# A change to a kernel

A Trainium2 kernel in raw Bass. Each change is traced through the code before it is run; then its result is given, and at the end why.

## The inputs

The reference program's inputs, by name, type and shape:

~~~text
x: float32 [1250, 768]
src: int32 [41250]
dst: int32 [41250]
L0_gnn_W1: float32 [1024, 768]
L0_gnn_att_src1: float32 [8, 128]
L0_gnn_att_dst1: float32 [8, 128]
L0_gnn_b1: float32 [1024]
L0_gnn_W2: float32 [768, 1024]
L0_gnn_att_src2: float32 [1, 768]
L0_gnn_att_dst2: float32 [1, 768]
L0_gnn_b2: float32 [768]
L0_ffn_phi: float32 [4, 1024, 768]
L0_ffn_w1: float32 [4, 768, 384]
L0_ffn_b1: float32 [4, 384]
L0_ffn_w2: float32 [4, 384, 768]
L0_ffn_b2: float32 [4, 768]
~~~

## The kernel

This version passes the check below. Parts that the changes do not touch are left out, as marked.

~~~python
import itertools
import math
import numpy as np
import concourse.bass as bass
from concourse import mybir
F32 = mybir.dt.float32
F16 = mybir.dt.float16
I32 = mybir.dt.int32
ALU = mybir.AluOpType
ACT = mybir.ActivationFunctionType
AX_X = mybir.AxisListType.X
ds = bass.ds
P = 128
N = 1250
NT = -(-N // P)
NP = NT * P
# ... lines 17 to 20 left out
D = 768
KD = D // P
HEADS = 8
C1 = HEADS * P
KC = C1 // P
EXPERTS = 4
SLOTS = 1024
HID = 384
KH = HID // P
ST = EXPERTS * SLOTS // P
STE = SLOTS // P
HALF = N // 2
BANK = 512
# ... lines 34 to 42 left out
STRIP = 32
STRIPS = P // STRIP
NO_NODE = 4095
MASK = 1e30
NONE = 2.0 ** -25
NONE_TIMES = MASK / 17.0
# ... lines 49 to 54 stand in the diff
    ((0, 0, 0, 3),), ((0, 0, 3, 2),), ((0, 0, 5, 3),), ((0, 0, 8, 2),), ((1, 0, 0, 3),), ((1, 0, 3, 4),),
)
S_NORM = 256.0
S_WEIGHT = 1024.0
S_ACT = 32.0
S_PROB = 4096.0
S_COMB = 1.0
S_TURN = 64.0
def at_least(eng, sem, value):
    if not isinstance(value, int) or value > 0:
        eng.wait_ge(sem, value)
def split_product(eng, out, lhs, rhs, first, last):
    (lh, ll), (rh, rl) = lhs, rhs
    eng.matmul(out, lh, rh, start=first, stop=False, skip_group_check=True)
    eng.matmul(out, lh, rl, start=False, stop=False, skip_group_check=True)
    return eng.matmul(out, ll, rh, start=False, stop=last, skip_group_check=True)
# ... lines 71 to 82 left out
        self.end, self.n = nc.sbuf_usable_end, 0
# ... lines 84 to 90 left out
def build(nc, x, edges, w1t, att1, gb1, w2t, att2, gb2, phi, fw1, fb1, fw2, fb2, out):
    mem = Memory(nc)
    taken = []
    def sem(name):
        taken.append(nc.alloc_semaphore(name=name))
        return taken[-1]
# ... lines 97 to 101 left out
    const = constants(nc, mem, sem)
    scratch = {
        "a1": nc.dram_tensor("a1_rows", [HEADS * NT, P], F32).ap(),
        "inv": nc.dram_tensor("inv_rows", [HEADS * len(DST_CHUNKS), BANK], F32).ap(),
        "a2": nc.dram_tensor("a2_rows", [2, NP], F32).ap(),
        "row_max": nc.dram_tensor("row_max_rows", [NT, P], F32).ap(),
        "logits": nc.dram_tensor("logits_t", [ST, P, N], F32).ap(),
        "x1": nc.dram_tensor("x1", [NP, D], F32).ap(),
# ... lines 110 to 114 left out
    mem.at = after_xw - NT * NP * 4
    ln_c = mem("ln_c", [P, NT, NP], F32)
    assert mem.at == after_xw
    mem.at = after_xw - NT * NP * 4
# ... lines 119 to 122 left out
    mem.at = after_xw + 2 * NP * 2
# ... lines 124 to 130 left out
    mem.at = temps
    in_s, in_bias = sem("in_s"), sem("in_bias")
    first_stage(nc, mem, early, sem, const, x, edges, w1t, att1, w2t, att2, gb1, h, nad1, scratch["a1"], s_row1,
                in_s, bias_col, in_bias, v2, ln_c)
    assert early.at <= after_xw
    mem.at = temps
    attend_heads(nc, mem, sem, const, ln_c, h, h1, nad1, s_row1, in_s, bias_col, in_bias, scratch["a1"],
                 scratch["inv"])
    new_part()
    mem.at = after_xw
# ... lines 141 to 144 left out
    mem.at = after_h1
    z = [mem(f"z_{q}", [P, NT, D], F16) for q in ("hi", "lo")]
    in_phi = [sem(f"in_phi{i}") for i in range(2)]
    ph_hi, ph_lo = sem("ph_hi"), sem("ph_lo")
    phf, ph, after_phi = second_layer(nc, mem, sem, const, ln_c, pt, h1t, z, v2, x2t, xw, w2t, fw1, gb2, x,
                                      scratch["a2"], scratch["x1"], phi, in_phi, ph_hi, ph_lo)
# ... lines 151 to 157 stand in the diff
    mem.at = base
# ... lines 159 to 165 stand in the diff
    mem.at = after_top
# ... lines 167 to 173 stand in the diff
    assert mem.at <= end_running
# ... lines 175 to 187 stand in the diff
    picks = mem("picks", [P, EXPERTS, EXPERTS], F32)
    one = mem("one", [P, 1], F32)
    ones = mem("ones", [P, P], F32)
    eps = mem("eps", [P, 1], F32)
    none = mem("none", [P, 1], F32)
    iota = mem("iota", [P, NP], F16)
    zeros = mem("zeros", [P, BANK], F16)
    filled, made = sem("const_filled"), sem("const_made")
    with nc.Block() as block:
        @block.gpsimd
        def _(eng):
            eng.memset(ident[:, :], 0.0).then_inc(filled, 1)
            eng.memset(picks[:, :, :], 0.0).then_inc(filled, 1)
            eng.memset(one[:, :], 1.0).then_inc(made, 1)
            eng.memset(ones[:, :], 1.0).then_inc(made, 1)
            eng.memset(eps[:, :], 1e-5).then_inc(made, 1)
            eng.memset(none[:, :], NONE).then_inc(made, 1)
            eng.memset(zeros[:, :], 0.0).then_inc(made, 1)
            eng.iota(iota[:, :], [[1, NP]], base=0, channel_multiplier=0,
                     allow_small_or_imprecise_dtypes=True).then_inc(made, 1)
            eng.wait_ge(filled, 2)
            eng.affine_select(out=ident[:, :], in_=ident[:, :], compare_op=ALU.not_equal, fill=1.0,
                              base=0, pattern=[[-1, P]], channel_multiplier=1).then_inc(made, 1)
            eng.affine_select(out=picks[:, :, :], in_=picks[:, :, :], compare_op=ALU.not_equal,
                              fill=1.0, base=0, pattern=[[1, EXPERTS], [-1, EXPERTS]],
                              channel_multiplier=0).then_inc(made, 1)
            eng.wait_ge(made, 8)
    return {"ident": ident, "picks": picks, "one": one, "ones": ones, "eps": eps, "none": none, "iota": iota, "zeros": zeros}
def first_stage(nc, mem, early, sem, const, rows, edges, w1t, att1, w2t, att2, bias, h, nad, a_rows, s_row, in_s,
                bias_col, in_bias, v2, ln_c):
    XS, XT, RING, PIECE = 4, 3, 3, 6
# ... lines 219 to 221 left out
    MOST = NT * -(-ET // GROUP)
    assert len(ON_DVE) == PIECES and PIECES % RING == 0
    early_at = early.at
    xs = early("xs", [P, XS, D], F32)
# ... lines 226 to 235 left out
    wt = [mem(f"wt_{q}", [P, KD, C1], F16) for q in ("hi", "lo")]
    after_wt = mem.at
    mem.at = wt_at
# ... lines 239 to 242 left out
    mem.at = after_wt - PIECE * HALF_PADDED * 2 // 32 * 32
# ... lines 244 to 246 left out
    mem.at = after_rows
    number = mem("number", [P, 3, N], F32)
    after_one = mem.at
    mem.at = after_wt
# ... lines 251 to 253 left out
    mem.at = after_one
# ... lines 255 to 258 left out
    dev, inv, rstd = (mem(n, [P, NT], F32) for n in ("dev", "inv", "rstd"))
# ... lines 260 to 273 left out
    mem.at = at_tiles
    minus_dst = mem("minus_dst", [P, ETP], F32)
    assert mem.at <= after_tiles
    mem.at = after_tiles
    tiles = mem("tiles", [P, NT], F16)
    ends = mem("ends", [P, 2 * NT], F32)
    top = mem("top", [2 * NT, 1], F32)
# ... lines 281 to 292 left out
    wt_hi, wt_lo = sem("fs_wt_hi"), sem("fs_wt_lo")
# ... lines 294 to 297 left out
    in_edges, iotas, pads, casts, prep = (
        sem("fs_in_edges"), sem("fs_iotas"), sem("fs_pads"), sem("fs_casts"), sem("fs_prep"))
# ... lines 300 to 376 left out
        def _(eng):
            eng.memset(level[:, :], LEVEL[0]).then_inc(levels, 1)
            eng.memset(minus_level[:, :], -LEVEL[1]).then_inc(levels, 1)
            eng.iota(up[:, :], [[1, ET]], base=1, channel_multiplier=0,
                     allow_small_or_imprecise_dtypes=True).then_inc(iotas, 1)
            eng.iota(down[:, :], [[-1, ET]], base=ET, channel_multiplier=0,
                     allow_small_or_imprecise_dtypes=True).then_inc(iotas, 1)
            eng.iota(tiles[:, :], [[1, NT]], base=0, channel_multiplier=0,
                     allow_small_or_imprecise_dtypes=True).then_inc(iotas, 1)
            eng.wait_ge(iotas, 3)
            eng.wait_ge(levels, 2)
            eng.wait_ge(casts, 7)
            for tile in range(3):
                eng.memset(number[:, tile, :], 0.0).then_inc(cleared, 1)
            eng.wait_ge(cleared, 3)
            eng.memset(number[:, 0, 0:1], 0.0).then_inc(number_ready, 2)
# ... lines 393 to 531 left out
            def finish(j):
                eng.wait_ge(ln_ready, j + 1)
                eng.scalar_tensor_tensor(ln_c[:, j, 0:N], lns[:, j % 2, :], NONE_TIMES, lns[:, j % 2, :],
                                         ALU.mult, ALU.min).then_inc(out_ready, 1)
# ... lines 536 to 689 left out
            def product(t):
                eng.wait_ge(x_lo, t + 1)
                if t >= 2:
                    eng.wait_ge(weighted_ready, t - 1)
                    eng.wait_ge(h_read, t - 1)
                for k in range(KD):
                    if t == 0:
                        eng.wait_ge(wt_lo, k + 1)
                    for c in range(2):
                        cols = slice(c * BANK, (c + 1) * BANK)
                        mm = split_product(eng, h_out(t)[:, cols], [q[:, t % XT, k, :] for q in xt],
                                           [q[:, k, cols] for q in wt], k == 0, k == KD - 1)
                mm.then_inc(h_done, 1)
# ... lines 703 to 755 left out
    STEPS = HEADS * NT
    RING = 3
# ... lines 758 to 760 left out
    top, neg_top, den, scaled, factor = (
        mem(n, [P, STEPS], F32) for n in ("top", "neg_top", "den", "scaled", "factor"))
    inv = mem("inv", [P, 2, BANK], F32)
# ... lines 764 to 767 left out
    pads, bias_ready = sem("at_pads"), sem("at_bias")
    relu_ready, base_ready, q_ready = sem("at_relu"), sem("at_base"), sem("at_q")
    neg_ready, p_ready, p_turned = sem("at_neg"), sem("at_p"), sem("at_pt")
# ... lines 771 to 824 left out
        def _(eng):
            eng.memset(q[:, :, N:NP], 0.0).then_inc(pads, 1)
            for k in range(STEPS):
                head, j = divmod(k, NT)
                eng.wait_ge(in_s, 16 * (head + 1))
                if k >= 2:
                    eng.wait_ge(q_ready, k - 1)
                eng.tensor_tensor(base[:, k % 2, 0:N], s_row[:, head % 2, 0:N], ln_c[:, j, 0:N], ALU.add)\
                   .then_inc(base_ready, 1)
# ... lines 834 to 929 left out
                        eng.tensor_scalar(spread[:, i * P:(i + 1) * P], const["ident"][:, :],
                                          factor[:, head * NT + a + i:head * NT + a + i + 1], None, ALU.mult)\
# ... lines 932 to 969 left out
def second_layer(nc, mem, sem, const, ln_c, pt, h1t, z, v2, x2t, xw, w2t, fw1, bias, x_in, a_rows, x_out, phi,
                 in_phi, ph_hi, ph_lo):
    RING = 4
# ... lines 973 to 979 left out
    mem.at = staged_at
    ew1f = mem("ew1f", [P, 2, W], F32)
    assert mem.at <= after_staged
    mem.at = after_staged
# ... lines 984 to 988 left out
    mem.at = after_soft - 2 * NP * 4
# ... lines 990 to 992 left out
    mem.at = after_staged
# ... lines 994 to 996 left out
    mem.at = after_soft
# ... lines 998 to 1000 left out
    dcol, nad, top, neg_top, den, scaled, factor = (
        mem(n, [P, NT], F32) for n in ("dcol", "nad", "top", "neg_top", "den", "scaled", "factor"))
# ... lines 1003 to 1006 left out
    in_w2 = [sem(f"sl_in_w2_{i}") for i in range(RING)]
# ... lines 1008 to 1010 left out
    nad_ready, relu_ready, base_ready, q_ready, neg_ready, p_ready = (
        sem("sl_nad"), sem("sl_relu"), sem("sl_base"), sem("sl_q"), sem("sl_neg"), sem("sl_p"))
# ... lines 1013 to 1025 left out
    with nc.psum_tensor("sl_a", [P, 3, BANK], F32) as turned3, \
            nc.psum_tensor("sl_b", [P, 5, BANK], F32) as five, nc.Block() as block:
        turned = turned3[:, :, :].rearrange("p b n -> p (b n)")
# ... lines 1029 to 1072 left out
        def _(eng):
            eng.memset(base[0:2, 1, N:NP], 0.0).then_inc(padded, 1)
            for j in range(NT):
                eng.wait_ge(in_s, 16)
                if j >= 2:
                    eng.wait_ge(q_ready, j - 1)
                eng.tensor_tensor(base[:, j % 2, :], s_row[:, :], ln_c[:, j, :], ALU.add)\
                   .then_inc(base_ready, 1)
# ... lines 1081 to 1266 left out
        def _(eng):
# ... lines 1268 to 1308 left out
            def turn_x2(j):
# ... lines 1310 to 1312 left out
                for k in range(KD):
                    mm = eng.transpose(x2_out[:, k * P:(k + 1) * P], normed[:, k * P:(k + 1) * P],
                                       const["ident"][:, :])
                mm.then_inc(x2_turned, 1)
            def inputs(j):
# ... lines 1318 to 1320 left out
                for k in range(KD):
                    if j == 0:
                        eng.wait_ge(ew1_lo, k + 1)
                    for c in range(W // BANK):
                        cols = slice(c * BANK, (c + 1) * BANK)
                        mm = split_product(eng, xw_out(j)[:, cols], [h[:, k, j * P:(j + 1) * P] for h in x2t],
# ... lines 1327 to 1338 left out
def dispatch(nc, mem, sem, const, x2t, xw, phi, fb1, running_max, hid, logits, slots_top, max_rows,
# ... lines 1340 to 1346 left out
    mem.at = after_phi
    neg = mem("neg", [P, 2], F32)
    den = mem("den", [P, 4], F32)
    inv = mem("inv", [P, 2], F32)
    g, g1, g2, th = (mem(n, [P, HID], F32) for n in ("g", "g1", "g2", "th"))
    kept = [sem(f"di_kept{i}") for i in range(2)]
    in_bias, zeroed, max_set, max_ready = (
        sem("di_in_bias"), sem("di_zeroed"), sem("di_max_set"), sem("di_max"))
# ... lines 1355 to 1360 stand in the diff
        sem("di_pt_hi"), sem("di_pt_lo"), sem("di_h"), sem("di_inv"), sem("di_gelu"), sem("di_th"))
    twice, hid_hi, hid_lo = sem("di_twice"), sem("di_hid_hi"), sem("di_hid_lo")
    max_turned, max_col, max_turned2, max_row, row_kept, in_top = (
# ... lines 1364 to 1366 left out
    top = mem("top", [P, 2], F32)
    with (
        nc.psum_tensor("di_l", [P, 3 * BANK], F32) as lp,
        nc.psum_tensor("di_t", [P, 3 * BANK], F32) as tp,
        nc.psum_tensor("di_h", [P, 2, BANK], F32) as hp,
        nc.Block() as block,
    ):
# ... lines 1374 to 1384 left out
        def _(eng):
            eng.dma_start(bias[:, :], fb1.to_broadcast([P, EXPERTS * HID])).then_inc(in_bias, 16)
            def step(s, u):
                w = (u + 1) % 2
                if s == -1:
                    eng.dma_start(phf[:, 1, :, :], phi[1, :, :, :]).then_inc(in_phi[1], 16)
                elif valid(s + 2):
                    eng.wait_ge(ph_lo, s + 1)
                    eng.dma_start(phf[:, u, :, :], phi[ds(s + 2, 1), :, :, :]).then_inc(in_phi[u], 16)
                if valid(s):
                    eng.wait_ge(lg_ready, s + 1)
                    eng.dma_start(logits[ds(s, 1), :, :], lg[:, u, :]).then_inc(kept[u], 16)
                if here(s):
                    at_least(eng, h_done, s)
                    for half, made in enumerate((pn_hi, pn_lo)):
                        eng.wait_ge(made, s + 1)
                        eng.dma_start_transpose(pt[half][:, :, :], pn[half][:, :]).then_inc(in_pt[half], 16)
            for s in range(-1, ST):
                step(s, s % 2)
            eng.wait_ge(l_done, ST)
# ... lines 1405 to 1411 stand in the diff
            eng.wait_ge(row_kept, 16)
            eng.dma_start(slots_top[:, :].rearrange("p (t n) -> p t n", t=NT),
                          max_rows.unsqueeze(0).to_broadcast([P, NT, P])).then_inc(in_top, 16)
            for u in range(2):
# ... lines 1416 to 1427 stand in the diff
                w = (u + 1) % 2
                if logits_end(s):
                    eng.wait_ge(turned_ready, 1)
                    eng.wait_ge(h_done, ST - 1)
                    eng.activation(pt[0][:, :, :].rearrange("p t n -> p (t n)"), tp[:, 0:NP],
                                   ACT.Copy, scale=S_PROB).then_inc(pt_hi, 1)
# ... lines 1434 to 1438 left out
                if logits_end(s):
                    eng.wait_ge(max_turned2, 1)
                    eng.activation(top_row[:, :], lp[0:NT, NP:NP + P], ACT.Copy, bias=-math.log(S_PROB))\
                       .then_inc(max_row, 1)
                if here(s - 2):
                    eng.wait_ge(gel, 4 * (s - 1))
                    at_least(eng, hid_hi, s - 2)
                    eng.activation(th[:, :], g2[:, :], ACT.Tanh, scale=0.7978845608028654)\
# ... lines 1447 to 1453 stand in the diff
                    at_least(eng, max_ready, s - 1)
                    at_least(eng, top_ready, s - 1)
                    at_least(eng, p_ready, s - 1)
                    at_least(eng, kept[u], 16 * ((s - u) // 2))
                    eng.activation(lg[:, u, :], lp[:, 0:N], ACT.Copy, scale=1.0 / (S_NORM * S_WEIGHT))\
                       .then_inc(lg_ready, 1)
                if valid(s):
# ... lines 1461 to 1464 left out
                    eng.activation(p[:, 0:N], lg[:, u, :], ACT.Exp, bias=neg[:, u:u + 1],
                                   accum_out=den[:, u:u + 1]).then_inc(p_ready, 1)
                if here(s):
                    eng.wait_ge(p_ready, s + 1)
                    at_least(eng, in_pt[0], 16 * s)
                    eng.activation(pn[0][:, 0:N], p[:, 0:N], ACT.Copy, scale=S_PROB).then_inc(pn_hi, 1)
            run(eng, step)
        @block.vector
        def _(eng):
            eng.wait_ge(in_bias, 16)
            eng.wait_ge(max_set, 1)
            def step(s, u):
# ... lines 1477 to 1492 left out
                if valid(s - 2):
                    k = s - 2
                    expert = k // STE
# ... lines 1496 to 1500 left out
                if here(s - 2):
                    eng.wait_ge(gel, 4 * k + 1)
                    eng.tensor_tensor(g1[:, :], g[:, :], g[:, :], ALU.mult).then_inc(gel, 1)
# ... lines 1504 to 1507 left out
                    eng.tensor_tensor(g2[:, :], g1[:, :], g[:, :], ALU.mult).then_inc(gel, 1)
                if here(s - 2):
                    k = s - 2
                    eng.wait_ge(th_ready, k + 1)
                    eng.scalar_tensor_tensor(g1[:, :], th[:, :], 1.0, g[:, :], ALU.add, ALU.mult)\
# ... lines 1513 to 1519 stand in the diff
                    at_least(eng, neg_ready, s - 1)
                    eng.tensor_reduce(top[:, u:u + 1], lg[:, u, :], AX_X, ALU.max).then_inc(top_ready, 1)
                    eng.wait_ge(top_ready, s + 1)
                    at_least(eng, p_ready, s - 1)
                    eng.tensor_scalar(neg[:, u:u + 1], top[:, u:u + 1], -1.0, None, ALU.mult)\
# ... lines 1525 to 1528 left out
                if valid(s):
                    eng.wait_ge(p_ready, s + 1)
                    at_least(eng, gel, 4 * (s - 1))
                    eng.reciprocal(inv[:, u:u + 1], den[:, u:u + 1]).then_inc(inv_ready, 1)
                    eng.wait_ge(inv_ready, 2 * s + 1)
                    eng.tensor_scalar(inv[:, u:u + 1], inv[:, u:u + 1], 1.0 / (S_PROB * S_ACT), None,
                                      ALU.mult).then_inc(inv_ready, 1)
# ... lines 1536 to 1545 left out
        def _(eng):
            eng.wait_ge(zeroed, 3)
            def step(s, u):
                w = (u + 1) % 2
                if valid(s):
                    eng.wait_ge(ph_lo, s + 1)
                    at_least(eng, lg_ready, s)
                    for k in range(KD):
                        for a, n in CHUNKS:
                            mm = split_product(eng, lp[:, a:a + n], [q[:, u, k, :] for q in ph],
# ... lines 1556 to 1558 left out
                if logits_end(s):
                    eng.wait_ge(p_ready, ST)
                    for t in range(NT):
                        mm = eng.transpose(tp[:, t * P:(t + 1) * P], p[:, t * P:(t + 1) * P],
                                           const["ident"][:, :])
                    mm.then_inc(turned_ready, 1)
                if logits_end(s):
                    eng.wait_ge(max_ready, ST)
                    eng.wait_ge(lg_ready, ST)
                    for t in range(NT):
                        mm = eng.transpose(lp[:, t * P:(t + 1) * P], running_max[:, t * P:(t + 1) * P],
                                           const["ident"][:, :])
                    mm.then_inc(max_turned, 1)
                if valid(s - 1):
                    expert = (s - 1) // STE
                    if logits_end(s):
                        eng.wait_ge(pt_lo, 1)
                    else:
                        for arrived in in_pt:
                            eng.wait_ge(arrived, 16 * s)
                    at_least(eng, gel, 4 * (s - 3) + 1)
                    for t in range(NT):
                        if logits_end(s) and t == NT // 2:
                            eng.wait_ge(max_col, 1)
                            eng.transpose(lp[0:NT, NP:NP + P], top_col[:, :], const["ident"][:, :])\
                               .then_inc(max_turned2, 1)
                        mm = split_product(eng, hp[:, w, 0:HID], [q[:, t, :] for q in pt],
                                           [q[:, t, ds(expert * HID, HID)] for q in xw],
                                           t == 0, t == NT - 1)
                    mm.then_inc(h_done, 1)
# ... lines 1589 to 1724 stand in the diff
                eng.tensor_tensor(g1[:, :], g[:, :], g[:, :], ALU.mult).then_inc(gel, 1)
                eng.wait_ge(gel, 4 * k + 2)
                eng.tensor_scalar(g1[:, :], g1[:, :], 0.044715, 1.0, ALU.mult, ALU.add).then_inc(gel, 1)
                eng.wait_ge(gel, 4 * k + 3)
                eng.tensor_tensor(g2[:, :], g1[:, :], g[:, :], ALU.mult).then_inc(gel, 1)
            def last_twice():
                eng.wait_ge(th_ready, ST)
# ... lines 1732 to 1808 stand in the diff
            return yp[:, u, :].rearrange("p (c n) -> p c n", c=2)[:, :, 0:G]
        def pairs(x, u):
            return x[:, u, :].rearrange("p (c n) -> p c n", c=2)
        def store(eng, t):
            rows = min(P, N - t * P)
            eng.wait_ge(y_ready, t + 1)
# ... lines 1815 to 1847 stand in the diff
        def _(eng):
            for k in range(K):
                eng.wait_ge(wt_hi, k + 1)
# ... lines 1851 to 1878 stand in the diff
                    for c in range(2):
                        split_product(eng, yp[:, u, c * BANK:c * BANK + G],
                                      [q[:, k, ds(t * P, P)] for q in comb],
                                      [q[:, k, c * G:(c + 1) * G] for q in wt], k == 0, False)
# ... lines 1883 to 1894 stand in the diff
    import concourse.bacc as bacc
    from concourse.bass_utils import run_bass_kernel_spmd
    given = {k.removeprefix("L0_"): np.asarray(v) for k, v in inputs.items()}
    x = np.zeros((NP, D), np.float32)
    x[:N] = given["x"]
# ... lines 1900 to 1922 left out
~~~

## The check

Each version is built for the chip and then run in the instruction-level simulator with its race detector on. The run must end, and the outputs must be finite and agree with the reference within bounds. A version can fail by a data race, a semaphore race, a deadlock, NaN or inf, wrong values, a read of memory that it has not written, or a refusal by the build. The simulator fills memory that was never written with NaN and refuses most reads of bytes that still belong to an earlier tile. The race detector takes semaphore waits and drains, with what follows from them, as order. Queue order serves between TensorE's matmuls and transposes, except in the row-tile case below; on another engine it does not order a compute instruction's write after an earlier compute instruction's read, whatever the distance. It also counts as data races, when nothing orders them, two engines on one PSUM bank and 32-partition quadrant, reads included; two matmuls from different row tiles of one tiling mode into one bank and quadrant; and two Pool instructions in which different Q7 cores both read or both write the same 16 partitions, the cores being counted from each operand's start partition. A wait on an engine's compute instruction covers its earlier compute instructions. Most reads of SBUF or PSUM bytes last written under another tensor's name are refused, padding included.

## Change 1, to the kernel above

~~~diff
--- before.py
+++ after.py
@@ -49,6 +49,7 @@
 TINY = 1e-16
 THIRD = 418
 EARLY_LOADS = 2
+FIRST_HALF = 640
 DST_CHUNKS = ((0, 4), (4, 3), (7, 3))
 PRODUCTS = (
     ((1, 1, 7, 3),), ((2, 1, 0, 3),), ((2, 1, 3, 4),), ((2, 1, 7, 3),),
@@ -151,7 +152,7 @@
     mem.at = temps
     running_max = mem("running_max", [P, NP], F32)
     end_running = mem.at
-    hid = [mem(f"hid_{q}", [P, ST, HID], F16) for q in ("hi", "lo")]
+    hid = [mem("hid_hi", [P, ST, HID + 2], F16), mem("hid_lo", [P, ST, HID], F16)]
     end_hid = mem.at
     slots_top = mem("slots_top", [P, NP], F32)
     after_top = mem.at
@@ -159,7 +160,7 @@
     comb = [mem(f"comb_{q}", [P, EXPERTS * KH, NP], F16) for q in ("hi", "lo")]
     end_comb = mem.at
     assert end_comb == after_xw
-    logits_in = mem("logits_in", [P, STE // 2, 2, HALF], F32)
+    logits_in = mem("logits_in", [P, STE // 2, 2, FIRST_HALF], F32)
     after_logits = mem.at
     assert after_logits <= temps
     in_logits = [sem(f"co_in{i}") for i in range(STE // 2)]
@@ -167,7 +168,8 @@
     last = dispatch(nc, mem, sem, const, x2t, xw, phi, fb1, running_max, hid, scratch["logits"], slots_top,
                     scratch["row_max"], phf, ph, after_phi, in_phi, ph_hi, ph_lo, logits_in, in_logits)
     mem.at = after_top
-    slot_sums = mem("slot_sums", [EXPERTS * STRIPS, NP], F32)
+    sums = mem("sums", [P, NT, EXPERTS], F32)
+    rows = [mem(f"rows_{q}", [P, NT // 2, HID], F16) for q in ("hi", "lo")]
     after_sums = mem.at
     mem.at = after_logits
     wf2 = [mem(f"wf2_{k}", [P, D], F32) for k in range((end_running - mem.at) // (D * 4))]
@@ -175,13 +177,14 @@
     mem.at = after_sums
     in_w2 = sem("in_expert_w2")
     late_at = (nc.sbuf_usable_end - (EXPERTS * KH - len(wf2)) * D * 4) // 64 * 64
-    wf2, sums_dram, sums_kept, pads = combine(nc, mem, sem, slots_top, hid, comb, slot_sums, logits_in, scratch["logits"], wf2, late_at, fw2,
-                  in_w2, in_logits, last)
+    wf2, sum_read, in_comb = combine(nc, mem, sem, slots_top, hid, comb, sums, rows, logits_in, scratch["logits"], wf2,
+                                     late_at, fw2, in_w2, in_logits, last)
     mem.at = end_running
     wt2 = [mem(f"wt2_{q}", [P, EXPERTS * KH, D], F16) for q in ("hi", "lo")]
     assert mem.at <= end_hid
     mem.at = after_sums
-    expert_outputs(nc, mem, sem, comb, slot_sums, sums_dram, sums_kept, pads, wf2, wt2, in_w2, fb2, scratch["x1"], out)
+    expert_outputs(nc, mem, sem, comb, sums, sum_read, in_comb, wf2, wt2, in_w2, fb2, scratch["x1"], out,
+                   const["ident"])
     assert mem.at <= late_at
 def constants(nc, mem, sem):
     ident = mem("ident", [P, P], F32)
@@ -1355,6 +1358,7 @@
     l_done, lg_ready = sem("di_l"), sem("di_lg")
     top_ready, neg_ready, p_ready, turned_ready = (
         sem("di_top"), sem("di_neg"), sem("di_p"), sem("di_turned"))
+    ones_set = sem("di_ones_set")
     pn_hi, pn_lo = sem("di_pn_hi"), sem("di_pn_lo")
     in_pt = [sem(f"di_in_pt_{q}") for q in ("hi", "lo")]
     pt_hi, pt_lo, h_done, inv_ready, gel, th_ready = (
@@ -1405,7 +1409,7 @@
             for u in range(2):
                 eng.wait_ge(kept[u], 16 * (EARLY_LOADS * 2 // 2))
             for i in range(EARLY_LOADS):
-                eng.dma_start(logits_in[:, i, :, :], logits[2 * i:2 * i + 2, :, 0:HALF]
+                eng.dma_start(logits_in[:, i, :, :], logits[2 * i:2 * i + 2, :, 0:FIRST_HALF]
                               .rearrange("s p n -> p s n")).then_inc(in_logits[i], 16)
             eng.wait_ge(max_row, 1)
             eng.dma_start(max_rows, top_row[:, :]).then_inc(row_kept, 16)
@@ -1416,12 +1420,14 @@
                 eng.wait_ge(kept[u], 16 * (ST // 2))
         @block.gpsimd
         def _(eng):
+            eng.memset(hid[0][:, :, HID:HID + 1], 1.0).then_inc(ones_set, 1)
             eng.memset(p[:, N:NP], 0.0).then_inc(zeroed, 1)
             for half in pn:
                 eng.memset(half[:, N:NP], 0.0).then_inc(zeroed, 1)
             eng.memset(running_max[:, :], -3e38).then_inc(max_set, 1)
             eng.wait_ge(max_set, 1)
             eng.wait_ge(zeroed, 3)
+            eng.wait_ge(ones_set, 1)
         @block.scalar
         def _(eng):
             def step(s, u):
@@ -1447,7 +1453,7 @@
                        .then_inc(th_ready, 1)
                 if here(s - 2):
                     eng.wait_ge(twice, s - 1)
-                    eng.activation(hid[0][:, ds(s - 2, 1), :], g1[:, :], ACT.Copy, scale=S_ACT / 2)\
+                    eng.activation(hid[0][:, ds(s - 2, 1), 0:HID], g1[:, :], ACT.Copy, scale=S_ACT / 2)\
                        .then_inc(hid_hi, 1)
                 if valid(s):
                     eng.wait_ge(l_done, s + 1)
@@ -1513,7 +1519,7 @@
                        .then_inc(twice, 1)
                     eng.wait_ge(hid_hi, k + 1)
                     eng.scalar_tensor_tensor(hid[1][:, ds(k, 1), :], g1[:, :], S_ACT / 2,
-                                             hid[0][:, ds(k, 1), :], ALU.mult, ALU.subtract)\
+                                             hid[0][:, ds(k, 1), 0:HID], ALU.mult, ALU.subtract)\
                        .then_inc(hid_lo, 1)
                 if valid(s):
                     eng.wait_ge(lg_ready, s + 1)
@@ -1589,136 +1595,142 @@
             run(eng, step)
     return {"g": g, "g1": g1, "g2": g2, "th": th, "gel": gel, "th_ready": th_ready, "twice": twice,
             "hid_hi": hid_hi, "hid_lo": hid_lo, "in_top": in_top}
-def combine(nc, mem, sem, top, hid, comb, slot_sums, lt, logits, wf, late_at, fw2, in_w, in_l, last):
+def combine(nc, mem, sem, top, hid, comb, sums, rows, lt, logits, wf, late_at, fw2, in_w, in_l, last):
     STEPS = STE // 2
     GROUPS = 2 * EXPERTS
-    COLS = ((0, 320), (320, HALF - 320))
-    p = mem("p", [P, 2, 2, HALF], F32)
-    ps = [mem(f"ps_{q}", [P, 2, 2, HALF], F16) for q in ("hi", "lo")]
-    ones = mem("ones", [P, STRIP], F16)
-    sum_row = mem("sum_row", [P, 2, HALF], F32)
+    TILES = NT // 2
+    TOTAL = GROUPS * TILES
+    RING = 8
+    p = mem("p", [P, 2, 2, FIRST_HALF], F32)
+    ps = [mem(f"ps_{q}", [P, 2, 2, FIRST_HALF], F16) for q in ("hi", "lo")]
     assert mem.at <= late_at
     mem.at = late_at
     wf = wf + [mem(f"wf2_{k}", [P, D], F32) for k in range(len(wf), EXPERTS * KH)]
-    sums_dram = nc.dram_tensor("slot_sums", [EXPERTS * STRIPS, N], F32).ap()
     g, g1, g2, th = (last[n] for n in ("g", "g1", "g2", "th"))
     gel, th_ready, twice, hid_hi, hid_lo = (last[n] for n in ("gel", "th_ready", "twice", "hid_hi", "hid_lo"))
-    sub_ready, p_ready, hi_ready, lo_ready, ones_ready = (
-        sem("co_sub"), sem("co_p"), sem("co_hi"), sem("co_lo"), sem("co_ones"))
-    used, bank_done, row_read = sem("co_used"), sem("co_bank"), sem("co_row_read")
-    c_hi, c_lo, pads = sem("co_chi"), sem("co_clo"), sem("co_pads")
-    sums_kept = [sem(f"co_sums_kept{i}") for i in range(2)]
+    sub_ready, p_ready, hi_ready, lo_ready = sem("co_sub"), sem("co_p"), sem("co_hi"), sem("co_lo")
+    used, bank_done = sem("co_used"), sem("co_bank")
+    c_hi, c_lo, sum_read = sem("co_chi"), sem("co_clo"), sem("co_sum_read")
+    in_comb = [sem(f"co_in_comb{t}") for t in range(TILES)]
     unscale = S_COMB / (S_PROB * S_ACT)
-    BLOCKS = [(ht, c) for ht in range(KH) for c in range(2)]
-    def groups(eng, steps, finish):
-        def one(G, v, more):
-            for i in range(1, STEPS):
-                steps(G, v, i)
-            if more:
-                steps(G + 1, 1 - v, 0)
-            finish(G, v)
-        steps(0, 0, 0)
-        one(0, 0, True)
-        one(1, 1, True)
-        with eng.Fori(1, GROUPS // 2 - 1) as pair:
-            one(2 * pair, 0, True)
-            one(2 * pair + 1, 1, True)
-        one(GROUPS - 2, 0, True)
-        one(GROUPS - 1, 1, False)
-    with (
-        nc.psum_tensor("co_c", [P, len(BLOCKS), BANK], F32) as cp,
-        nc.psum_tensor("co_s", [P, 2, BANK], F32) as sp,
-        nc.Block() as block,
-    ):
+    def part(G):
+        half, expert = divmod(G, EXPERTS)
+        return half * FIRST_HALF, FIRST_HALF if half == 0 else N - FIRST_HALF, expert
+    def done_with(eng, k):
+        G, i = divmod(k, STEPS)
+        if i == STEPS - 1:
+            eng.wait_ge(bank_done, TILES * (G + 1))
+        else:
+            eng.wait_ge(used, (STEPS - 1) * G + i + 1)
+    def walk(step, evict):
+        step(0, 0)
+        for G in range(GROUPS):
+            for i in range(2 if G else 1, STEPS):
+                step(G, i)
+            if G + 1 < GROUPS:
+                step(G + 1, 0)
+            for t in range(TILES - 1):
+                evict(G, t)
+            if G + 1 < GROUPS:
+                step(G + 1, 1)
+            evict(G, TILES - 1)
+    with nc.psum_tensor("co_c", [P, RING, BANK], F32) as cp, nc.Block() as block:
         @block.sync
         def _(eng):
-            def load(G, v, i):
-                at_least(eng, sub_ready, STEPS * (G - 1) + i + 1)
-                half, expert = G // EXPERTS, G % EXPERTS
-                eng.dma_start(lt[:, i, :, :],
-                              logits[ds(expert * STE + 2 * i, 2), :, ds(half * HALF, HALF)]
-                              .rearrange("s p n -> p s n")).then_inc(in_l[i], 16)
+            def load(G, i):
+                a, w, expert = part(G)
+                if G >= 1:
+                    eng.wait_ge(sub_ready, STEPS * (G - 1) + i + 1)
+                slots = expert * STE + 2 * i
+                eng.dma_start(lt[:, i, :, 0:w], logits[slots:slots + 2, :, a:a + w].rearrange("s p n -> p s n"))\
+                   .then_inc(in_l[i], 16)
+            def turn(G):
+                a, w, expert = part(G)
+                for t in range(TILES):
+                    m = TILES * G + t
+                    for q, made in enumerate((c_hi, c_lo)):
+                        eng.wait_ge(made, m + 1)
+                        eng.dma_start_transpose(comb[q][:, expert * KH:(expert + 1) * KH, a + t * P:a + (t + 1) * P],
+                                                rows[q][:, t, :]).then_inc(in_comb[t], 16)
             for G in range(GROUPS):
                 for i in range(EARLY_LOADS if G == 0 else 1, STEPS):
-                    load(G, G % 2, i)
+                    load(G, i)
                 if G + 1 < GROUPS:
-                    load(G + 1, (G + 1) % 2, 0)
+                    load(G + 1, 0)
                 if G == 2:
                     eng.wait_ge(hid_lo, ST)
                 if 1 <= G < GROUPS - 1:
                     for k in range(2 * G - 2, 2 * G):
                         eng.dma_start(wf[k][:, :], fw2[:, k, :]).then_inc(in_w, 16)
-        @block.gpsimd
-        def _(eng):
-            for q in comb:
-                eng.memset(q[:, :, N:NP], 0.0).then_inc(pads, 1)
-            eng.memset(slot_sums[:, :], 1.0).then_inc(pads, 1)
-            eng.memset(ones[:, :], 1.0).then_inc(ones_ready, 1)
-            eng.wait_ge(pads, 3)
+                if G >= 1:
+                    turn(G - 1)
+            turn(GROUPS - 1)
         @block.scalar
         def _(eng):
-            def step(G, v, i):
+            def step(G, i):
                 k = STEPS * G + i
                 u = i % 2
+                w = part(G)[1]
                 eng.wait_ge(sub_ready, k + 1)
-                eng.activation(p[:, u, :, :], p[:, u, :, :], ACT.Exp).then_inc(p_ready, 1)
+                eng.activation(p[:, u, :, 0:w], p[:, u, :, 0:w], ACT.Exp).then_inc(p_ready, 1)
                 eng.wait_ge(p_ready, k + 1)
-                at_least(eng, used, k - 1)
-                eng.activation(ps[0][:, u, :, :], p[:, u, :, :], ACT.Copy).then_inc(hi_ready, 1)
-                if isinstance(G, int) and G == 0 and i == 2:
+                if k >= 2:
+                    done_with(eng, k - 2)
+                eng.activation(ps[0][:, u, :, 0:w], p[:, u, :, 0:w], ACT.Copy).then_inc(hi_ready, 1)
+                if G == 0 and i == 2:
                     eng.wait_ge(gel, 4 * ST)
                     eng.activation(th[:, :], g2[:, :], ACT.Tanh, scale=0.7978845608028654).then_inc(th_ready, 1)
-                if isinstance(G, int) and G == 0 and i == 3:
+                if G == 0 and i == 3:
                     eng.wait_ge(twice, ST)
-                    eng.activation(hid[0][:, ST - 1, :], g1[:, :], ACT.Copy, scale=S_ACT / 2).then_inc(hid_hi, 1)
-            def finish(G, v):
-                half, expert = G // EXPERTS, G % EXPERTS
-                for n, (ht, c) in enumerate(BLOCKS):
-                    a, w = COLS[c]
-                    eng.wait_ge(bank_done, len(BLOCKS) * G + n + 1)
-                    eng.activation(comb[0][:, ds(expert * KH + ht, 1), ds(half * HALF + a, w)],
-                                   cp[:, n, 0:w], ACT.Copy, scale=unscale).then_inc(c_hi, 1)
-                eng.wait_ge(used, STEPS * (G + 1))
-                at_least(eng, sums_kept[v], 8 * (G - v))
-                for c, (a, w) in enumerate(COLS):
-                    eng.activation(sum_row[:, v, a:a + w], sp[:, c, 0:w], ACT.Copy,
-                                   scale=S_COMB / S_PROB)\
-                       .then_inc(row_read, 1)
-                eng.wait_ge(row_read, 2 * G + 2)
-                eng.dma_start(sums_dram[ds(expert * STRIPS, STRIPS), ds(half * HALF, HALF)],
-                              sum_row[0:P:STRIP, v, :]).then_inc(sums_kept[v], 16)
-            groups(eng, step, finish)
+                    eng.activation(hid[0][:, ST - 1, 0:HID], g1[:, :], ACT.Copy, scale=S_ACT / 2).then_inc(hid_hi, 1)
+            def evict(G, t):
+                m = TILES * G + t
+                a, w, expert = part(G)
+                eng.wait_ge(bank_done, m + 1)
+                if G >= 1:
+                    eng.wait_ge(in_comb[t], 32 * G)
+                eng.activation(sums[:, a // P + t, expert:expert + 1], cp[:, m % RING, HID:HID + 1], ACT.Copy,
+                               scale=S_COMB / S_PROB).then_inc(sum_read, 1)
+                eng.activation(rows[0][:, t, :], cp[:, m % RING, 0:HID], ACT.Copy, scale=unscale).then_inc(c_hi, 1)
+            walk(step, evict)
         @block.vector
         def _(eng):
             def subtract(G, i):
                 k = STEPS * G + i
-                half = G // EXPERTS
                 u = i % 2
+                a, w, expert = part(G)
                 eng.wait_ge(in_l[i], 16 * (G + 1))
-                at_least(eng, lo_ready, k - 1)
-                eng.tensor_tensor(p[:, u, :, :], lt[:, i, :, :],
-                                  top[:, ds(half * HALF, HALF)].unsqueeze(1)
-                                  .to_broadcast([P, 2, HALF]), ALU.subtract).then_inc(sub_ready, 1)
-            def step(G, v, i):
+                if k >= 2:
+                    eng.wait_ge(lo_ready, k - 1)
+                eng.tensor_tensor(p[:, u, :, 0:w], lt[:, i, :, 0:w],
+                                  top[:, a:a + w].unsqueeze(1).to_broadcast([P, 2, w]), ALU.subtract)\
+                   .then_inc(sub_ready, 1)
+            def step(G, i):
                 k = STEPS * G + i
                 u = i % 2
+                w = part(G)[1]
                 if i < STEPS - 1 and i != 1:
                     subtract(G, i + 1)
-                elif i == STEPS - 1 and not (isinstance(G, int) and G + 1 == GROUPS):
+                elif i == STEPS - 1 and G + 1 < GROUPS:
                     subtract(G + 1, 0)
                 eng.wait_ge(hi_ready, k + 1)
-                eng.tensor_tensor(ps[1][:, u, :, :], p[:, u, :, :], ps[0][:, u, :, :], ALU.subtract)\
+                eng.tensor_tensor(ps[1][:, u, :, 0:w], p[:, u, :, 0:w], ps[0][:, u, :, 0:w], ALU.subtract)\
                    .then_inc(lo_ready, 1)
                 if i == 1:
                     subtract(G, 2)
-            def finish(G, v):
-                half, expert = G // EXPERTS, G % EXPERTS
-                for n, (ht, c) in enumerate(BLOCKS):
-                    a, w = COLS[c]
-                    eng.wait_ge(c_hi, len(BLOCKS) * G + n + 1)
-                    place = (slice(None), ds(expert * KH + ht, 1), ds(half * HALF + a, w))
-                    eng.scalar_tensor_tensor(comb[1][place], cp[:, n, 0:w], unscale, comb[0][place],
-                                             ALU.mult, ALU.subtract).then_inc(c_lo, 1)
+                if G == 0 and i == 1:
+                    last_inputs()
+                if G == 0 and i == 2:
+                    last_twice()
+                if G == 1 and i == 1:
+                    last_low()
+            def evict(G, t):
+                m = TILES * G + t
+                eng.wait_ge(c_hi, m + 1)
+                if G >= 1:
+                    eng.wait_ge(in_comb[t], 32 * G)
+                eng.scalar_tensor_tensor(rows[1][:, t, :], cp[:, m % RING, 0:HID], unscale, rows[0][:, t, :],
+                                         ALU.mult, ALU.subtract).then_inc(c_lo, 1)
             def last_inputs():
                 k = ST - 1
                 eng.wait_ge(gel, 4 * k + 1)
@@ -1732,77 +1744,59 @@
                 eng.scalar_tensor_tensor(g1[:, :], th[:, :], 1.0, g[:, :], ALU.add, ALU.mult).then_inc(twice, 1)
             def last_low():
                 eng.wait_ge(hid_hi, ST)
-                eng.scalar_tensor_tensor(hid[1][:, ST - 1, :], g1[:, :], S_ACT / 2, hid[0][:, ST - 1, :],
+                eng.scalar_tensor_tensor(hid[1][:, ST - 1, :], g1[:, :], S_ACT / 2, hid[0][:, ST - 1, 0:HID],
                                          ALU.mult, ALU.subtract).then_inc(hid_lo, 1)
             eng.wait_ge(last["in_top"], 16)
             subtract(0, 0)
-            step(0, 0, 0)
+            walk(step, evict)
+        @block.tensor
+        def _(eng):
             for G in range(GROUPS):
-                for i in range(1, STEPS):
-                    step(G, G % 2, i)
-                    if G == 0 and i == 1:
-                        last_inputs()
-                    if G == 0 and i == 2:
-                        last_twice()
-                    if G == 1 and i == 1:
-                        last_low()
-                if G + 1 < GROUPS:
-                    step(G + 1, (G + 1) % 2, 0)
-                finish(G, G % 2)
-        @block.tensor
-        def _(eng):
-            eng.wait_ge(ones_ready, 1)
-            def group(G, v):
-                expert = G % EXPERTS
+                expert = part(G)[2]
+                if G == 2:
+                    eng.wait_ge(hid_lo, ST)
                 for i in range(STEPS):
-                    k = STEPS * G + i
-                    eng.wait_ge(lo_ready, k + 1)
-                    for n, (ht, c) in enumerate(BLOCKS):
-                        a, w = COLS[c]
-                        if i == 0:
-                            at_least(eng, c_lo, len(BLOCKS) * (G - 1) + n + 1)
+                    eng.wait_ge(lo_ready, STEPS * G + i + 1)
+                    for t in range(TILES):
+                        m = TILES * G + t
+                        bank = m % RING
+                        if i == 0 and m >= RING:
+                            eng.wait_ge(c_lo, m - RING + 1)
+                            eng.wait_ge(sum_read, m - RING + 1)
                         for s in range(2):
-                            last = split_product(
-                                eng, cp[:, n, 0:w],
-                                [q[:, ds(expert * STE + 2 * i + s, 1), ht * P:(ht + 1) * P] for q in hid],
-                                [q[:, i % 2, s, a:a + w] for q in ps],
-                                i == 0 and s == 0, i == STEPS - 1 and s == 1)
+                            slot = expert * STE + 2 * i + s
+                            high, low = (q[:, i % 2, s, t * P:(t + 1) * P] for q in ps)
+                            begin, end = i == 0 and s == 0, i == STEPS - 1 and s == 1
+                            eng.matmul(cp[:, bank, 0:HID + 1], high, hid[0][:, slot, 0:HID + 1],
+                                       start=begin, stop=False, skip_group_check=True)
+                            eng.matmul(cp[:, bank, 0:HID], high, hid[1][:, slot, :],
+                                       start=False, stop=False, skip_group_check=True)
+                            mm = eng.matmul(cp[:, bank, 0:HID + 1], low, hid[0][:, slot, 0:HID + 1],
+                                            start=False, stop=end, skip_group_check=True)
                         if i == STEPS - 1:
-                            last.then_inc(bank_done, 1)
-                    if i == 0:
-                        at_least(eng, row_read, 2 * G)
-                    for c, (a, w) in enumerate(COLS):
-                        for n, (s, q) in enumerate(itertools.product(range(2), ps)):
-                            mm = eng.matmul(sp[STRIP * n:STRIP * (n + 1), c, 0:w], ones[:, :],
-                                            q[:, i % 2, s, a:a + w], start=i == 0, stop=i == STEPS - 1,
-                                            skip_group_check=True)
-                    mm.then_inc(used, 1)
-            group(0, 0)
-            group(1, 1)
-            eng.wait_ge(hid_lo, ST)
-            with eng.Fori(1, GROUPS // 2) as pair:
-                group(2 * pair, 0)
-                group(2 * pair + 1, 1)
-    return wf, sums_dram, sums_kept, pads
-def expert_outputs(nc, mem, sem, comb, slot_sums, sums_dram, sums_kept, pads, wf, wt, in_w, fb2, x1, out):
+                            mm.then_inc(bank_done, 1)
+                    if i < STEPS - 1:
+                        mm.then_inc(used, 1)
+    return wf, sum_read, in_comb
+def expert_outputs(nc, mem, sem, comb, sums, sum_read, in_comb, wf, wt, in_w, fb2, x1, out, ident):
     K = EXPERTS * KH
     G = D // 2
-    R = EXPERTS * STRIPS
+    R = EXPERTS
     bf = mem("bf", [R, D], F32)
     bt = [mem(f"bt_{q}", [R, D], F16) for q in ("hi", "lo")]
     st = [mem(f"st_{q}", [R, NP], F16) for q in ("hi", "lo")]
-    ones = mem("ones", [R, 2], F16)
     xs = mem("xs", [P, 2, D], F32)
     y = mem("y", [P, 2, D], F32)
-    inv = mem("inv", [P, 2], F32)
-    in_b, sums_in = sem("eo_in_b"), sem("eo_sums_in")
+    total = mem("total", [P, NT], F32)
+    inv = mem("inv", [P, 2, NT], F32)
+    in_b = sem("eo_in_b")
     in_x, kept = [sem(f"eo_in_x{i}") for i in range(2)], [sem(f"eo_kept{i}") for i in range(2)]
-    ones_ready, small_hi, small_lo, wt_hi, wt_lo = (
-        sem("eo_ones"), sem("eo_small_hi"), sem("eo_small_lo"), sem("eo_wt_hi"), sem("eo_wt_lo"))
+    turned, small_hi, small_lo, wt_hi, wt_lo = (
+        sem("eo_turned"), sem("eo_small_hi"), sem("eo_small_lo"), sem("eo_wt_hi"), sem("eo_wt_lo"))
     done, inv_ready, y_ready = sem("eo_done"), sem("eo_inv"), sem("eo_y")
     with (
         nc.psum_tensor("eo_y", [P, 2, 2 * BANK], F32) as yp,
-        nc.psum_tensor("eo_r", [P, 2, BANK], F32) as rp,
+        nc.psum_tensor("eo_s", [P, 3 * BANK], F32) as tp,
         nc.Block() as block,
     ):
         def banks(u):
@@ -1815,33 +1809,24 @@
             eng.dma_start(out[t * P:t * P + rows, :], y[0:rows, t % 2, :]).then_inc(kept[t % 2], 16)
         @block.sync
         def _(eng):
-            eng.dma_start(bf[:, :], fb2.unsqueeze(1).to_broadcast([EXPERTS, STRIPS, D]))\
-               .then_inc(in_b, 16)
+            eng.dma_start(bf[:, :], fb2).then_inc(in_b, 16)
             for t in range(NT):
                 u = t % 2
                 if t >= 2:
                     eng.wait_ge(y_ready, t - 1)
                 eng.dma_start(xs[:, u, :], x1[t * P:(t + 1) * P, :]).then_inc(in_x[u], 16)
-                if t == 1:
-                    eng.wait_ge(pads, 3)
-                    for q in sums_kept:
-                        eng.wait_ge(q, 16 * EXPERTS)
-                    eng.dma_start(slot_sums[:, 0:N], sums_dram).then_inc(sums_in, 16)
                 if t >= 1:
                     store(eng, t - 1)
             store(eng, NT - 1)
             for u in range(2):
                 eng.wait_ge(kept[u], 16 * (NT // 2))
-        @block.gpsimd
-        def _(eng):
-            eng.memset(ones[:, :], 1.0).then_inc(ones_ready, 1)
         @block.scalar
         def _(eng):
             eng.wait_ge(in_w, 16 * K)
             for k in range(K):
                 eng.activation(wt[0][:, k, :], wf[k][:, :], ACT.Copy, scale=S_WEIGHT).then_inc(wt_hi, 1)
-            eng.wait_ge(sums_in, 16)
-            eng.activation(st[0][:, :], slot_sums[:, :], ACT.Copy).then_inc(small_hi, 1)
+            eng.wait_ge(turned, 1)
+            eng.activation(st[0][:, :], tp[0:R, 0:NP], ACT.Copy).then_inc(small_hi, 1)
             eng.wait_ge(in_b, 16)
             eng.activation(bt[0][:, :], bf[:, :], ACT.Copy, scale=S_WEIGHT).then_inc(small_hi, 1)
         @block.vector
@@ -1851,28 +1836,37 @@
                 eng.scalar_tensor_tensor(wt[1][:, k, :], wf[k][:, :], S_WEIGHT, wt[0][:, k, :],
                                          ALU.mult, ALU.subtract).then_inc(wt_lo, 1)
             eng.wait_ge(small_hi, 2)
-            eng.tensor_tensor(st[1][:, :], slot_sums[:, :], st[0][:, :], ALU.subtract)\
-               .then_inc(small_lo, 1)
+            eng.tensor_tensor(st[1][:, :], tp[0:R, 0:NP], st[0][:, :], ALU.subtract).then_inc(small_lo, 1)
             eng.scalar_tensor_tensor(bt[1][:, :], bf[:, :], S_WEIGHT, bt[0][:, :], ALU.mult,
                                      ALU.subtract).then_inc(small_lo, 1)
+            eng.wait_ge(sum_read, 2 * EXPERTS * (NT // 2))
+            eng.tensor_reduce(total[:, :], sums[:, :, :], AX_X, ALU.add).then_inc(inv_ready, 1)
+            eng.wait_ge(inv_ready, 1)
+            eng.tensor_scalar(inv[:, 0, :], total[:, :], S_WEIGHT, TINY, ALU.mult, ALU.max).then_inc(inv_ready, 1)
+            eng.wait_ge(inv_ready, 2)
+            eng.reciprocal(inv[:, 1, :], inv[:, 0, :]).then_inc(inv_ready, 1)
+            eng.wait_ge(inv_ready, 3)
             for t in range(NT):
                 u = t % 2
                 eng.wait_ge(done, t + 1)
-                eng.reciprocal(inv[:, u:u + 1], rp[:, u, 0:1]).then_inc(inv_ready, 1)
-                eng.wait_ge(inv_ready, 2 * t + 1)
-                eng.tensor_scalar(inv[:, u:u + 1], inv[:, u:u + 1], 1.0 / S_WEIGHT, None, ALU.mult)\
-                   .then_inc(inv_ready, 1)
-                eng.wait_ge(inv_ready, 2 * t + 2)
                 eng.wait_ge(in_x[u], 16 * (t // 2 + 1))
                 if t >= 2:
                     eng.wait_ge(kept[u], 16 * (t // 2))
-                eng.scalar_tensor_tensor(pairs(y, u), banks(u), inv[:, u:u + 1], pairs(xs, u),
+                eng.scalar_tensor_tensor(pairs(y, u), banks(u), inv[:, 1, t:t + 1], pairs(xs, u),
                                          ALU.mult, ALU.add).then_inc(y_ready, 1)
         @block.tensor
         def _(eng):
-            eng.wait_ge(ones_ready, 1)
+            eng.wait_ge(sum_read, 2 * EXPERTS * (NT // 2))
+            for t in range(NT):
+                mm = eng.transpose(tp[0:R, t * P:(t + 1) * P], sums[:, t, :], ident[:, :])
+            mm.then_inc(turned, 1)
+            for arrived in in_comb:
+                eng.wait_ge(arrived, 32 * EXPERTS)
             def tile(t, u):
                 at_least(eng, y_ready, t - 1)
+                if isinstance(t, int) and t == 1:
+                    for arrived in in_comb:
+                        eng.wait_ge(arrived, 32 * 2 * EXPERTS)
                 for k in range(K):
                     if isinstance(t, int) and t == 0:
                         eng.wait_ge(wt_lo, k + 1)
@@ -1883,12 +1877,9 @@
                 if isinstance(t, int) and t == 0:
                     eng.wait_ge(small_lo, 2)
                 for c in range(2):
-                    split_product(eng, yp[:, u, c * BANK:c * BANK + G],
-                                  [q[:, ds(t * P, P)] for q in st],
-                                  [q[:, c * G:(c + 1) * G] for q in bt], False, True)
-                for n, q in enumerate(st):
-                    last = eng.matmul(rp[:, u, 0:2], q[:, ds(t * P, P)], ones[:, :],
-                                      start=n == 0, stop=n == 1)
+                    last = split_product(eng, yp[:, u, c * BANK:c * BANK + G],
+                                         [q[:, ds(t * P, P)] for q in st],
+                                         [q[:, c * G:(c + 1) * G] for q in bt], False, True)
                 last.then_inc(done, 1)
             rolled(eng, tile, 0, 2, NT, NT)
 def kernel(**inputs):
~~~

### Trace

1. Hunks in order.
- `FIRST_HALF = 640`.
- `hid[0]` widens to HID+2 columns. `logits_in` widens to 640.
- `slot_sums` is replaced by `sums` [P,10,4] and `rows` [P,5,384] fp16 twice. The call signatures follow.
- Dispatch gains `ones_set`, a Pool memset of column 384, 640-wide early loads, and 0:HID slices.
- `combine` is rewritten: nodes on PSUM partitions, 8 ring banks, DMA transposes into `comb`, semaphores `sum_read` and `in_comb[t]`, and a `walk` order.
- `expert_outputs` takes sums by PE transpose into `tp`, uses R=4, and computes one reciprocal for all tiles.

2. Space. `p` and `ps` take 10240+10240 bytes, `rows` 7680, `sums` 160. Combine now reaches about 28320 past `after_top`; the old reach was about 30184. `expert_outputs` needs bf 3072, bt 3072, st 5120, xs 6144, y 6144 and about 120, so it reaches about 31512. `assert mem.at <= late_at` guards that. The starts of `base` and `temps` are in left-out lines, so the total cannot be formed. `wt2` needs 36864 bytes, and hid gives 24704+24576. The 128-byte shift of `slots_top` against `phf` and `g` rests on left-out lines too.

3. Ones column. Who writes `hid[0][:, slot, 384]`? The Pool memset covers all 32 slots under the same name, and `eng.wait_ge(ones_set, 1)` ends that Pool stream before combine. The scalar writes only 0:HID, including the last slot in combine. Column 385 is never read. The early loads read logits 0..3 after both `kept` waits, unchanged.

4. Group geometry. Half 0 is columns 0..639 and half 1 is 640..1249 with w=610. Tile t=4 of half 1 reads ps columns 512:640, while only 512:610 are fresh. Are 610:640 unwritten? Groups 0..3 wrote all 640 in both `u` slots, so they hold finite values ordered by `lo_ready`. They feed node rows 1250..1279 only, and `store` writes `min(P, N - t*P)` = 98 rows. No harm follows, and the old comb pad memset is replaced by transposes that reach column 1279.

5. PSUM accumulation. The first matmul writes 385 fp32 columns (1540 bytes, one bank) with start on 128 partitions. The hid_lo matmul writes 0:384 without start, then low × hi writes 385. The Trainium skill's PSUM page says `first_mm` clears the bits of the bank and later writes add. Banks hold one group each. The sum column receives high and low once, each against 1.0.

6. Bank reuse. m=8 (G=1, t=3) takes bank 0 and waits `c_lo` ≥ 1 and `sum_read` ≥ 1. `c_lo` follows `c_hi`, so all three readers of m=0 are done. m=14 waits 7, m=39 waits 32. The scalar reads bank m twice, then vector reads it after `c_hi` m+1 while scalar moves to m+1, another bank. No two engines share a bank.

7. `used` and `bank_done`. `used` rises 3 per group and `bank_done` 5. `done_with(k-2)` for k=2: used ≥ 1. For k=5: index 3, bank_done ≥ 5. For k=6: G=1, i=0, used ≥ 4. For k=31: index 29 = (7,1), used ≥ 23. These match the PE increments. Vector writes ps[1] after `hi_ready`, which inherits the wait.

8. Vector subtract order is (0,0),(0,1),(0,2),(0,3),(1,0), increasing in k, so sub_ready counts hold. subtract(k) waits `lo_ready` k-1, that is lo(k-2) done, which frees `p[u]`. The hi copy of k-2 precedes that lo.

9. Deadlock question. Scalar and vector go step(0,0..3), step(1,0), evict(0,0..3), step(1,1), evict(0,4), step(1,2).. . PE (1,0) needs c_lo ≥ 2, given by evict(0,1), before step(1,2) asks for used 4. PE (G,0) needs at most evict index 5G-4 = (G-1,1), which stands before step(G,1). Sync at G=1 issues loads (1,1..3) and (2,0), the latter waiting for sub_ready 5, made in step(0,3). It then runs turn(0), needing evict(0,4) after step(1,1), whose subtract(1,2) uses a load already issued. At G=2 loads wait for 6, 7, 8, then 9, all made in steps (1,0) to (1,3); turn(1) needs evict(1,4) after step(2,1), with load (2,2) issued. At G=3, load (3,3) waits for 12, subtract(2,3), from step(2,2), which needs only turn(0) from evict(1,t). G=7 repeats this. No cycle appears.

10. The tail inputs: last_inputs in vector step (0,1) raises gel, scalar (0,2) computes th, last_twice in (0,2), scalar (0,3) writes hid hi, last_low in (1,1). Expert 3 is first read at G=3, and PE waits `hid_lo` at G=2.

11. `in_comb[t]` receives 16 from each of two transposes per group. The DMA page of the Trainium skill warns that in-flight DMAs sharing a semaphore can fill one another's count. Can group G's transposes meet a 32G wait early? They need c_hi of evict(G,t), issued after the scalar's own 32G wait, so no group G increment can stand in. Vector's 32G wait follows that c_hi, hence is already met. The expert-stage wait for 128 is settled by evict(4,t), and 256 is the total of all increments.

12. rows reuse. rows[0] is rewritten after 32G, which includes the low transpose of G-1, itself after c_lo, so vector's read of rows[0] is done.

13. Transpose legality. Issued from sync, fp16, 128 partitions, SBUF destination. Column offsets are multiples of 256 bytes, the middle step 2560 bytes, and `rows` lies 192 bytes past `after_top`, each a multiple of 32. Result: comb[p, kh, n] = rows[n, kh·128+p], the convention of `pt` from `pn`. The destination's strided middle dim differs from pt's; the skill mentions a non-contiguous mid-dim as slower, not illegal. All combine transposes are on one stream.

14. Expert stage. `sum_read` reaches 40 = 2·4·5, and sums indices 0..4 and 5..9 are all written. The fp32 transposes give tp[0:4, 1280 columns] in three banks, each 128-column piece inside one bank; 4+3 banks fit. Scalar reads tp after `turned`, vector after small_hi 2. Each vector instruction has one PSUM input.

15. Does `ident` survive? `comb` is 61440 bytes ending at after_xw, the size implied for xw, and dispatch reads xw and ident together. So comb lies on xw.

16. Scaling: inv = 1/(1024·total), and yp carries S_WEIGHT in both terms. comb carries 1/(4096·32) against S_ACT, and sums 1/4096. These agree with the old 1/rp/S_WEIGHT. Bias terms use four rows instead of sixteen strips with the same total.

17. Tile 0 uses comb columns 0..127 after 128. Tile 1 waits for all, provided `rolled(eng, tile, 0, 2, NT, NT)` gives t=1 as an int; its body is left out, and the arguments suggest two peeled tiles.

18. No fault was followed to a failure. The riskiest new access is the rows-to-comb transpose pipeline, closed by `eng.wait_ge(in_comb[t], 32 * G)` ahead of the scalar's c_hi. Residual risk lies in unseen layout totals and the strided transpose destination. The forecast is a pass.

Verdict before the run: it passes the check (chance of passing: 80 in 100).

### Result

The version passed the check. It also gave the right result on a Trainium2 chip.

## Why change 1 passed

A near version failed with a data race:

~~~text
PsumBankConflict: PSUM bank conflict (core 0): DVE READ(co_c) and the earlier Activation READ(co_c) both use PSUM bank 0, partitions 0-31, and nothing orders them: the earlier instruction is Activation instruction #1049 and engine DVE is only synchronized with Activation instructions through #1048.
Prior Instruction I-18695 : ACT Activation out=[dt.float32@sums_123_18412_set:[[40, 128], [1, 1]]] in=[dt.float32@co_c_set+384:[[4096, 128], [1, 1]], 0, 0.000244140625, 0] func=ActivationFunctionType.Copy  update:S[co_sum_read]++1
[cut]
~~~

From that version to this one (the hunks that bear on the fault; 5 others are left out):

~~~diff
--- before.py
+++ after.py
@@ -1690,7 +1690,7 @@
                 if G >= 1:
                     eng.wait_ge(in_comb[t], 32 * G)
-                eng.activation(rows[0][:, t, :], cp[:, m % RING, 0:HID], ACT.Copy, scale=unscale).then_inc(c_hi, 1)
                 eng.activation(sums[:, a // P + t, expert:expert + 1], cp[:, m % RING, HID:HID + 1], ACT.Copy,
                                scale=S_COMB / S_PROB).then_inc(sum_read, 1)
+                eng.activation(rows[0][:, t, :], cp[:, m % RING, 0:HID], ACT.Copy, scale=unscale).then_inc(c_hi, 1)
             walk(step, evict)
         @block.vector
~~~

The tightest place is the PSUM bank that Activation and DVE both read in `evict`. Activation reads `cp[:, m % RING, HID:HID + 1]` into `sums`, then `cp[:, m % RING, 0:HID]` into `rows[0]`, and only the second read carries `.then_inc(c_hi, 1)`. DVE reads the same bank after `eng.wait_ge(c_hi, m + 1)`. By the stated check a wait on an engine's compute instruction covers its earlier compute instructions, so both Activation reads are ordered before the DVE read.

In the near version the `rows[0]` copy, with `c_hi`, came first and the `sums` copy followed. The same DVE wait then covered only the first read. The message shows this: DVE was synchronized through Activation instruction #1048, and I-18695, reading `co_c_set+384` and raising `co_sum_read`, was #1049. Column 384 and columns 0:384 are disjoint but share a bank and partitions. The PSUM page of the skill counts that as a collision on the chip, two reads included; the near version was not run there.

Against reuse by TensorE, `eng.wait_ge(c_lo, m - RING + 1)` and `eng.wait_ge(sum_read, m - RING + 1)` guard the bank. In the passing version the first already implies the second.

The trace in hindsight. The forecast was right. Step 6 decided it: "The scalar reads bank m twice, then vector reads it after `c_hi`". It did not say that the issue order of the two activations carries the proof, and step 18 named the `rows` to `comb` transposes as the riskiest access instead. Steps 2 and 15 rested partly on left-out layout lines, step 17 on the left-out body of `rolled`. Step 13 left the strided transpose destination open; the passing check and the correct chip result settle it for this shape, and show that the layout and the split of tile 1 work here.

To carry over. When one engine reads a PSUM bank several times before handing it to another engine, check that the other engine's wait covers the last of those reads, as a wait on a semaphore raised by that last read does, even where the columns are disjoint and both sides only read.
